# A change to a kernel

A Trainium2 kernel in raw Bass. Each change is traced through the code before it is run; then its result is given, and at the end why.

## The inputs

From the reference program:

~~~python
kernel_name = 'mk_gnn_preln_d4_gnn_r8_64db58'
~~~

The reference program's inputs, by name, type and shape:

~~~text
x: float32 [12500, 128]
src: int32 [200000]
dst: int32 [200000]
edge_weight: float32 [200000]
node_vec1: float32 [12500, 1]
L0_gnn_W1: float32 [128, 256]
L0_gnn_b1: float32 [256]
L0_gnn_W2: float32 [256, 128]
L0_gnn_b2: float32 [128]
L1_gnn_W: float32 [128, 128]
L1_gnn_b: float32 [128]
L2_gnn_W: float32 [128, 128]
L2_gnn_b: float32 [128]
L3_gnn_Wf: float32 [256, 1]
L3_gnn_bf: float32 [1]
L3_gnn_f_gamma: float32 [1]
L3_gnn_f_beta: float32 [1]
L3_gnn_Wg: float32 [4, 256, 32]
L3_gnn_bg: float32 [4, 32]
L3_gnn_g_gamma: float32 [4, 32]
L3_gnn_g_beta: float32 [4, 32]
L3_gnn_n_gamma: float32 [128]
L3_gnn_n_beta: float32 [128]
~~~

## The kernel

This version passes the check below. Parts that the changes do not touch are left out, as marked.

~~~python
from contextlib import ExitStack
import concourse.bass as bass
import concourse.mybir as mybir
P = 128
F = 128
HALF = 16
BODY = 2 * HALF
CW = 7
ACW = F + 2
PSLOTS = 4
LN_EPS = 1e-5
NORM_EPS = 1e-12
BN_EPS = 1e-5
TINY = 1e-30
class Steps:
    def __init__(self, eng, sem, start, per_round):
        self.eng, self.sem, self.start, self.n, self.per_round = eng, sem, start, 0, per_round
    def __call__(self, ins):
        self.n += 1
        ins.then_inc(self.sem, 1)
        self.eng.wait_ge(self.sem, self.start + self.n)
    def end(self):
        assert self.n == self.per_round, self.n
def gnn_kernel(nc, x, src, dst, edge_weight, node_vec1, L0_W1, L0_b1, L0_W2, L0_b2, L1_W, L1_b, L2_W, L2_b,
# ... lines 25 to 34 left out
    ROUNDS = -(-(NT + NW) // BODY)
    NI = ROUNDS * BODY
    HALVES = 2 * ROUNDS
    TROWS = NI - NW
    NTAB = NI + BODY
    CHUNKS = NW // CW
    assert CHUNKS * CW == NW and NI % P == 0 and TROWS >= NT
    IG = NI // P
# ... lines 43 to 47 left out
    SCW = F + 1
    ctx = ExitStack()
    with ctx:
# ... lines 51 to 61 left out
        ptable = dram("ptable", [NPAD, ACW])
        zrows = dram("zrows", [HALVES, P, HALF * ACW])
# ... lines 64 to 66 left out
        acc = sb("acc", [P, NW + 1, ACW])
        acc_flat = acc[:].rearrange("p w f -> p (w f)")
        ring = sb("ring", [P, BODY, ACW])
# ... lines 70 to 72 left out
        zbuf = sb("zbuf", [P, HALF, ACW + SCW])
# ... lines 74 to 79 left out
        ones = sb("ones", [P, P])
# ... lines 81 to 92 left out
        w_z = sb("w_z", [P, 2, SCW])
        b1c = sb("b1c", [P, HM])
        rows = sb("rows", [1, 12, SCW])
        B2, BL1, BL2, BGF, GAMMA, BETA, NGAMMA, NBETA, RT0, RT1, RT2, RT3 = range(12)
        wide = sb("wide", [P, 4, SCW])
# ... lines 98 to 102 left out
        bank = [ctx.enter_context(nc.psum_tensor(f"bank{b}", [P, 512], f32)) for b in range(8)]
        gathered = [sem(f"gathered{u}") for u in range(BODY)]
        gathers = [CHUNKS // 2] * (2 * CW) + [IG] * 3 + [0] * (BODY - 2 * CW - 3)
# ... lines 106 to 127 left out
        s_dlrow, s_tr, s_kept, s_dlout = (sem(n) for n in ("dl_row", "transposed", "tables_kept", "dl_out"))
# ... lines 129 to 141 left out
        item_t = small[:, 9, 0:IG].bitcast(i32)
        item_off = small[:, 10, 0:IG // 2 + 1].bitcast(i16)[:, 0:IG]
# ... lines 144 to 152 left out
        le = work[:, 2:4, :].rearrange("p b c -> p (b c)")[:, 0:IG * NW].rearrange("p (g w) -> p g w", g=IG)
# ... lines 154 to 156 left out
        with nc.Block() as block:
            @block.gpsimd
            def _(pool):
                nc.gpsimd.memset(pads.bitcast(i32)[:, 0:P], 0)
                nc.gpsimd.memset(pads.bitcast(i32)[:, P:2 * P], FAR).then_inc(s_pad, 1)
                nc.gpsimd.memset(xs[:, NW - 1, :], 0.0).then_inc(s_pad, 1)
                nc.gpsimd.memset(node_w[:], 0.0).then_inc(s_pad, 1)
                for m in (ident[:], shift, wrap, first):
                    nc.gpsimd.memset(m, 0.0).then_inc(s_act, 1)
                nc.gpsimd.memset(ones[:], 1.0)
                nc.gpsimd.memset(eps_ln[:], LN_EPS)
                pool.wait_ge(s_act, 4)
                for m, base, step, cm in ((ident[:], 0, -1, 1), (shift, -1, -1, 1), (wrap, P - 1, -1, P), (first, 0, 0, 1)):
                    nc.gpsimd.affine_select(out=m, in_=m, compare_op=ALU.not_equal, fill=1.0, base=base,
                                            pattern=[[step, P]], channel_multiplier=cm)
                kw = dict(allow_small_or_imprecise_dtypes=True)
                nc.gpsimd.iota(iota_col[:], [[1, P]], base=0, channel_multiplier=0, **kw)
                nc.gpsimd.iota(iota_row[:], [[0, 1]], base=0, channel_multiplier=1, **kw)
                nc.gpsimd.iota(node_id[:], [[P, NW + 1]], base=0, channel_multiplier=1, **kw)
                nc.gpsimd.iota(item_id[:, 0:IG], [[P, IG]], base=0, channel_multiplier=1, **kw)
                nc.gpsimd.iota(wplus1[:, 0:NW], [[1, NW]], base=1, channel_multiplier=0, **kw).then_inc(s_const, 1)
                with pool.Fori(0, CHUNKS // 2) as i:
                    for b in range(2):
                        pool.wait_ge(s_dve, 1 + SEARCH * i + (b + 1) * (CW + 1))
                        pool.sem_inc(s_act, 1)
                        for k in range(CW):
                            pool.indirect_dma_start(
                                out=found_i[:, b, k, :], out_offset=None, in_=dst_rows,
                                in_offset=bass.IndirectOffsetOnAxis(ap=tile_idx[:, b * CW + k:b * CW + k + 1], axis=0),
                            ).then_inc(gathered[b * CW + k], 16)
                with pool.Fori(0, IG) as g:
                    pool.wait_ge(s_dve, MERGED + 2 * g + 1)
                    pool.sem_inc(s_act, 1)
                    for k, rows_of in enumerate((src_rows, dst_rows, ew_rows)):
                        o = got[:, k, :]
                        pool.indirect_dma_start(
                            out=o if k == 2 else o.bitcast(i32), out_offset=None, in_=rows_of,
# ... lines 194 to 199 stand in the diff
                                        (ew_rows, edge_weight, pads[:, 0:P])):
                    sp.dma_start(rows_of[0:NT - 1, :], a[0:full].rearrange("(t e) -> t e", e=P)).then_inc(s_rows, 16)
                    sp.dma_start(rows_of[NT - 1:NT, 0:ETAIL], a[full:E].rearrange("(t e) -> t e", t=1)).then_inc(s_rows, 16)
                    if ETAIL < P:
                        sp.dma_start(rows_of[NT - 1:NT, ETAIL:P], pad[0:1, ETAIL:P]).then_inc(s_rows, 16)
                    else:
                        sp.dma_start(rows_of[NT:NT + 1, :], pad[0:1, :]).then_inc(s_rows, 16)
                    sp.dma_start(rows_of[NT:TROWS, :], pad[0:TROWS - NT, :]).then_inc(s_rows, 16)
                sp.wait_ge(s_rows, 12 * 16)
                sp.dma_start(last_i, dst_rows[:, P - 1:P].rearrange("t o -> o t")).then_inc(s_last, 16)
                sp.wait_ge(s_wout, 1)
                sp.dma_start(item_win.rearrange("(g p) -> p g", p=P), item_off).then_inc(s_win, 16)
                sp.wait_ge(s_win, 16)
                sp.dma_start(win_tab[:], item_win.rearrange("(o i) -> o i", o=1)).then_inc(s_win, 16)
                sp.wait_ge(s_added, PSLOTS)
                sp.dma_start(dl_rows[NI:NTAB, :], no_dst).then_inc(s_win, 16)
                with sp.Fori(0, IG) as g:
                    sp.wait_ge(s_dlrow, g + 1)
# ... lines 218 to 224 stand in the diff
                act.dma_start(xs[:, 0:NW - 1, :], x[0:(NW - 1) * P, :].rearrange("(w p) f -> p w f", p=P)).then_inc(s_x, 16)
                act.dma_start(xs[0:TAIL, NW - 1, :], x[(NW - 1) * P:N, :]).then_inc(s_x, 16)
                loads = [
                    (w1[:], L0_W1), (w2[:], L0_W2.rearrange("(m p) f -> p m f", p=P)),
                    (wload[:, 0, :], L1_W), (wload[:, 1, :], L2_W), (b1c[:], L0_b1.rearrange("(m p) -> p m", p=P)),
                    (rows[:, B2, 0:F], L0_b2.rearrange("(o f) -> o f", o=1)),
                    (rows[:, BL1, 0:F], L1_b.rearrange("(o f) -> o f", o=1)),
                    (rows[:, BL2, 0:F], L2_b.rearrange("(o f) -> o f", o=1)),
                    (rows[:, BGF, 0:F], bg.rearrange("(o h) k -> o (h k)", o=1)),
                    (rows[:, BGF, F:SCW], bf.rearrange("(o f) -> o f", o=1)),
                    (rows[:, GAMMA, 0:F], g_gamma.rearrange("(o h) k -> o (h k)", o=1)),
                    (rows[:, GAMMA, F:SCW], f_gamma.rearrange("(o f) -> o f", o=1)),
                    (rows[:, BETA, 0:F], g_beta.rearrange("(o h) k -> o (h k)", o=1)),
                    (rows[:, BETA, F:SCW], f_beta.rearrange("(o f) -> o f", o=1)),
                    (rows[:, NGAMMA, 0:F], n_gamma.rearrange("(o f) -> o f", o=1)),
                    (rows[:, NBETA, 0:F], n_beta.rearrange("(o f) -> o f", o=1)),
                    (node_w[:, 0:NW - 1], node_vec1[0:(NW - 1) * P, :].rearrange("(w p) o -> p (w o)", p=P)),
                    (node_w[0:TAIL, NW - 1:NW], node_vec1[(NW - 1) * P:N, :]),
                ]
                for part in range(2):
                    loads.append((w_z[:, part, 0:F].rearrange("p (h k) -> p h k", h=NH),
                                  Wg[:, part * F:(part + 1) * F, :].rearrange("h d k -> d h k")))
                    loads.append((w_z[:, part, F:SCW], Wf[part * F:(part + 1) * F, :]))
                for to, of in loads:
                    act.dma_start(to, of).then_inc(s_weights, 16)
                act.wait_ge(s_weights, 16 * len(loads))
                act.wait_ge(s_x, 32)
                act.wait_ge(s_pe, 1)
                nc.scalar.copy(w_l1[:], bank[6][:, 0:F])
                nc.scalar.copy(w_l2[:], bank[6][:, F:2 * F])
                act.wait_ge(s_dve, SEARCHED + 3)
                nc.scalar.activation(deg_r, deg, ACT.Sqrt).then_inc(s_cnt, 1)
                with act.Fori(0, IG) as g:
# ... lines 258 to 263 left out
            def _(dve):
# ... lines 265 to 269 left out
                nc.vector.memset(acc[:, :, F + 1:ACW], 0.0)
# ... lines 271 to 281 left out
                with dve.Fori(0, CHUNKS // 2) as i:
                    step = Steps(dve, s_dve, 1 + SEARCH * i, SEARCH)
                    for b in range(2):
                        w0 = (2 * i + b) * CW
                        for k in range(CW):
                            step(nc.vector.tensor_scalar(junk16, last_b, dyn(node_id, w0 + k, 1), 0.0, ALU.is_lt, ALU.add,
                                                         accum_out=dyn(tile_cnt, w0 + k, 1)))
                        step(nc.vector.tensor_scalar(tile_idx[:, b * CW:(b + 1) * CW], dyn(tile_cnt, w0, CW), 0.0, None, ALU.add))
                    for b in range(2):
                        w0 = (2 * i + b) * CW
                        for k in range(CW):
                            dve.wait_ge(gathered[b * CW + k], 16 * i + 16)
                        step(nc.vector.tensor_copy(found[:, b], found_i[:, b]))
                        step(nc.vector.tensor_tensor(lower[:, b], found[:, b],
                                                     dyn(node_id, w0, CW).unsqueeze(2).to_broadcast([P, CW, F]), ALU.is_lt))
                        step(nc.vector.tensor_reduce(in_tile[:, b * CW:(b + 1) * CW], lower[:, b], AX.X, ALU.add))
                        step(nc.vector.scalar_tensor_tensor(dyn(row_ptr, w0, CW), dyn(tile_cnt, w0, CW), float(P),
                                                            in_tile[:, b * CW:(b + 1) * CW], ALU.mult, ALU.add))
                    step.end()
                step = Steps(dve, s_dve, SEARCHED, MERGED - SEARCHED)
                nc.vector.memset(row_ptr[:, NW:NW + 1], float(E))
                step(nc.vector.memset(tile_cnt[:, NW:NW + 1], float(E // P)))
                dve.wait_ge(s_pe, 2)
                step(nc.vector.tensor_tensor(deg, bank[4][:, 0:NW], row_ptr[:, 0:NW], ALU.subtract))
                nc.vector.tensor_scalar(no_edges[:], deg, 0.0, None, ALU.is_equal)
                step(nc.vector.tensor_scalar(deg, deg, 1.0, None, ALU.add))
                step(nc.vector.tensor_tensor(bound[:, 0:NW], bank[5][:, 0:NW], wplus1[:, 0:NW], ALU.add))
                step(nc.vector.tensor_tensor(le, bound[:, 0:NW].unsqueeze(1).to_broadcast([P, IG, NW]),
                                             item_id[:, 0:IG].unsqueeze(2).to_broadcast([P, IG, NW]), ALU.is_le))
                step(nc.vector.tensor_reduce(item_w[:, 0:IG], le, AX.X, ALU.add))
                nc.vector.tensor_scalar(item_w128[:, 0:IG], item_w[:, 0:IG], float(P), None, ALU.mult)
                nc.vector.tensor_scalar(item_off, item_w[:, 0:IG], float(ACW), None, ALU.mult).then_inc(s_wout, 1)
                step(nc.vector.tensor_tensor(item_t, item_id[:, 0:IG], item_w[:, 0:IG], ALU.subtract))
                step.end()
                with dve.Fori(0, IG) as g:
# ... lines 317 to 323 stand in the diff
                    dve.wait_ge(gathered[2 * CW + 2], 16 * g + 16)
                    step(nc.vector.tensor_scalar(dyn(dl_tab, g * P, P), bank[1][:, 0:P], 0.0, None, ALU.add))
                    step.end()
                step = Steps(dve, s_dve, MERGED + 2 * IG, 1)
                dve.wait_ge(s_cnt, 1)
                step(nc.vector.reciprocal(dinv[:], deg_r))
            @block.tensor
            def _(pe):
                pe.wait_ge(s_const, 1)
                pe.wait_ge(s_weights, 16 * 22)
                nc.tensor.transpose(bank[6][:, 0:F], wload[:, 0, :], ident[:])
                nc.tensor.transpose(bank[6][:, F:2 * F], wload[:, 1, :], ident[:]).then_inc(s_pe, 1)
                pe.wait_ge(s_lastc, 1)
                for c in range(0, TROWS, 512):
                    n = min(512, TROWS - c)
                    nc.tensor.matmul(bank[c // 512][:, 0:n], ones[0:1, :], last_f[:, c:c + n], start=True, stop=True).then_inc(s_lastb, 1)
                pe.wait_ge(s_dve, SEARCHED + 1)
                nc.tensor.matmul(bank[4][:, 0:NW], shift, row_ptr[:, 0:NW], start=True, stop=False)
                nc.tensor.matmul(bank[4][:, 0:NW], wrap, row_ptr[:, 1:NW + 1], start=False, stop=True)
                nc.tensor.matmul(bank[5][:, 0:NW], first, tile_cnt[:, 1:NW + 1], start=True, stop=True).then_inc(s_pe, 1)
                with pe.Fori(0, IG) as g:
                    pe.wait_ge(s_kept, 2 * g + 1)
                    pe.wait_ge(s_dlrow, g + 1)
                    pe.wait_ge(s_dve, MERGED + 2 * g + 1)
                    pe.wait_ge(gathered[2 * CW + 2], 16 * g + 16)
                    nc.tensor.transpose(bank[0][:, 0:P], got_f[:, 0, :], ident[:])
                    nc.tensor.transpose(bank[1][:, 0:P], got_f[:, 1, :], ident[:])
                    nc.tensor.transpose(bank[0][:, 2 * P:3 * P], got[:, 2, :], ident[:]).then_inc(s_tr, 1)
        PSPLIT = [(0, 4), (4, CW)]
        std, rstd = small[:, 0, 0:CW], small[:, 1, 0:CW]
        def layernorm_steps(dve, step, w0, s_root, roots, scale, to, tmp):
            dve.sem_inc(s_tick, 1)
            for k in range(CW):
                last = nc.vector.bn_stats(stats[:, k, :], windows(xs, w0 + k).rearrange("p w f -> p (w f)"))
            step(last)
            dve.sem_inc(s_tick, 1)
# ... lines 360 to 382 left out
        def linear_chunk(of_t, w, brow, s_lin):
            for b, (k0, k1) in enumerate(PSPLIT):
                for k in range(k0, k1):
                    o = bank[2 + b][:, (k - k0) * F:(k - k0 + 1) * F]
                    nc.tensor.matmul(o, of_t[:, k * F:(k + 1) * F], w, start=True, stop=False)
                    last = nc.tensor.matmul(o, ones[0:1, :], rows[:, brow, 0:F], start=False, stop=True)
# ... lines 389 to 394 left out
        def store_table(sp, c, s_table):
            sp.sem_inc(s_tick, 1)
            sp.dma_start(node_rows(table, c), windows(acc, c * CW, CW)).then_inc(s_table, 16)
        def stage_indices(h, q):
            nc.scalar.copy(idx_stage[:, h, :], dyn(src_tab, q * HALF, HALF)).then_inc(s_staged, 1)
        def gather_rounds(pool, no, tab, slots):
            with pool.Fori(0, ROUNDS) as i:
                for h in range(2):
                    pool.wait_ge(s_staged, no * (HALVES + 2) + 2 * i + h + 1)
                    pool.sem_inc(s_tick, 1)
# ... lines 405 to 409 left out
        def item_windows(q, engine):
            _, vals = nc.values_load_multi_w_load_instructions(
                win_tab[0:1, bass.ds(q * HALF, HALF)], engines=[engine], min_val=0, max_val=NW * ACW,
                skip_runtime_bounds_check_because="an item's window is one of the windows")
            return vals
        def pass_over_edges(no, weighted, count_weights):
            items0 = no * NI
            cols = F + 1 if count_weights else F
            with nc.Block() as block:
# ... lines 419 to 422 left out
                def _(act):
                    stage_indices(0, 0)
                    stage_indices(1, 1)
                    with act.Fori(0, ROUNDS) as i:
                        for h in range(2):
                            act.wait_ge(s_added, PSLOTS + items0 + BODY * i + (h + 1) * HALF)
                            act.sem_inc(s_tick, 1)
# ... lines 430 to 452 left out
                def _(pe):
                    with pe.Fori(0, ROUNDS) as i:
                        for h in range(2):
                            pe.wait_ge(s_onehot, no * (HALVES + 1) + 2 * i + h + 1)
# ... lines 457 to 467 left out
        s_v, s_root, s_table, s_mask = (sem(n) for n in ("ln0_steps", "ln0_root", "ln0_table", "ln0_mask"))
        with nc.Block() as block:
            @block.vector
            def _(dve):
                nc.vector.tensor_tensor(deg_r, dinv[:], is_node[:], ALU.mult).then_inc(s_mask, 1)
                dve.wait_ge(s_mask, 1)
                with dve.Fori(0, CHUNKS) as c:
                    step = Steps(dve, s_v, LN_STEPS * c, LN_STEPS)
# ... lines 476 to 479 left out
                with act.Fori(0, CHUNKS) as c:
                    act.wait_ge(s_v, LN_STEPS * c + 2)
                    layernorm_root(s_root)
            @block.sync
            def _(sp):
                with sp.Fori(0, CHUNKS) as c:
                    sp.wait_ge(s_v, LN_STEPS * (c + 1))
                    store_table(sp, c, s_table)
                sp.wait_ge(s_table, 16 * CHUNKS)
        pass_over_edges(0, weighted=False, count_weights=True)
        s_v, s_tr, s_kept, s_hid, s_h1, s_lin, s_table, s_root = (sem(n) for n in (
            "mlp_steps", "mlp_transposed", "mlp_kept", "mlp_hidden", "mlp_relu", "mlp_out", "mlp_table", "mlp_root"))
        HC = CC // 2
        with nc.Block() as block:
            @block.vector
            def _(dve):
                step = Steps(dve, s_v, 0, 4)
                step(nc.vector.tensor_scalar(deg, acc[:, 0:NW, F], TINY, None, ALU.max))
                dve.wait_ge(s_root, 1)
                step(nc.vector.reciprocal(dinv2[:], deg_r))
                step(nc.vector.tensor_scalar(deg, acc[:, 0:NW, F], 0.0, None, ALU.is_gt))
                step(nc.vector.tensor_tensor(dinv2[:], dinv2[:], deg, ALU.mult))
                step.end()
                with dve.Fori(0, CHUNKS) as c:
                    step = Steps(dve, s_v, 4 + 2 * c, 2)
                    y = chunk(work[:, 0, :])
                    step(nc.vector.tensor_tensor(y, windows(acc, c * CW, CW), over_f(dyn(dinv, c * CW, CW)), ALU.mult))
                    dve.wait_ge(s_lin, c + 1)
                    for b, (k0, k1) in enumerate(PSPLIT):
                        last = nc.vector.tensor_tensor(windows(acc, c * CW + k0, k1 - k0), chunk(bank[6 + b][:, 0:(k1 - k0) * F]),
                                                       over_f(dyn(dinv, c * CW + k0, k1 - k0), k1 - k0), ALU.mult)
                    step(last)
                    step.end()
            @block.tensor
# ... lines 514 to 520 stand in the diff
                        for j in range(2):
                            last = nc.tensor.matmul(bank[2 + 2 * m + j][:, 0:HC], w1[:, m * P:(m + 1) * P],
                                                    work[:, 1, j * HC:(j + 1) * HC], start=True, stop=True)
                    last.then_inc(s_hid, 1)
                    pe.wait_ge(s_h1, c + 1)
                    for b, (k0, k1) in enumerate(PSPLIT):
                        for k in range(k0, k1):
                            for m in range(HM):
                                last = nc.tensor.matmul(bank[6 + b][:, (k - k0) * F:(k - k0 + 1) * F],
                                                        work[:, 2 + m, k * F:(k + 1) * F], w2[:, m, :],
                                                        start=(m == 0), stop=(m == HM - 1))
                    last.then_inc(s_lin, 1)
            @block.scalar
            def _(act):
                act.wait_ge(s_v, 1)
                nc.scalar.activation(deg_r, deg, ACT.Sqrt).then_inc(s_root, 1)
                with act.Fori(0, CHUNKS) as c:
                    act.wait_ge(s_tr, c + 1)
                    keep_transposed(work[:, 1, :], s_kept)
                    act.wait_ge(s_hid, c + 1)
                    for m in range(HM):
                        for j in range(2):
                            last = nc.scalar.activation(work[:, 2 + m, j * HC:(j + 1) * HC], bank[2 + 2 * m + j][:, 0:HC],
                                                        ACT.Relu, bias=b1c[:, m:m + 1])
                    last.then_inc(s_h1, 1)
            @block.sync
            def _(sp):
                with sp.Fori(0, CHUNKS) as c:
                    sp.wait_ge(s_v, 4 + 2 * c + 2)
                    store_table(sp, c, s_table)
                sp.wait_ge(s_table, 16 * CHUNKS)
        pass_over_edges(1, weighted=False, count_weights=False)
        s_v, s_root, s_table, s_tot, s_wide, s_zero = (sem(n) for n in (
            "l1_steps", "l1_root", "l1_table", "l1_total", "l1_wide", "l1_zero"))
        zero_row = work[:, 3, 0:F]
        L1_STEPS = 3 + LN_STEPS
        with nc.Block() as block:
            @block.vector
            def _(dve):
                dve.wait_ge(s_wide, 1)
                step = Steps(dve, s_v, 0, 1)
                step(nc.vector.tensor_copy(wide[:, 0, 0:F], bank[1][:, 0:F]))
                with dve.Fori(0, CHUNKS) as c:
                    step = Steps(dve, s_v, 1 + L1_STEPS * c, L1_STEPS)
# ... lines 565 to 571 left out
                dve.wait_ge(s_table, 16 * CHUNKS)
# ... lines 573 to 575 left out
            def _(pool):
                nc.gpsimd.memset(zero_row, 0.0).then_inc(s_zero, 1)
                pool.wait_ge(s_tot, CHUNKS + 1)
                pool.wait_ge(s_table, 16 * CHUNKS)
                nc.gpsimd.memset(acc[:, NW // 2:NW, 0:F], 0.0)
            @block.tensor
            def _(pe):
                nc.tensor.matmul(bank[1][:, 0:F], ones[0:1, :], rows[:, B2, 0:F], start=True, stop=True).then_inc(s_wide, 1)
                pe.wait_ge(s_zero, 1)
                nc.tensor.matmul(bank[0][:, 0:F], ones[:], zero_row, start=True, stop=False, skip_group_check=True)
                with pe.Fori(0, CHUNKS) as c:
                    pe.wait_ge(s_v, 1 + L1_STEPS * (c + 1))
                    for k in range(CW):
                        last = nc.tensor.matmul(bank[0][:, 0:F], ones[:], windows(acc, c * CW + k).rearrange("p w f -> p (w f)"),
                                                start=False, stop=False, skip_group_check=True)
                    last.then_inc(s_tot, 1)
                nc.tensor.matmul(bank[0][:, 0:F], ones[:], zero_row, start=False, stop=True, skip_group_check=True).then_inc(s_tot, 1)
# ... lines 593 to 598 left out
            def _(sp):
                with sp.Fori(0, CHUNKS) as c:
                    sp.wait_ge(s_v, 1 + L1_STEPS * (c + 1))
                    store_table(sp, c, s_table)
                sp.wait_ge(s_table, 16 * CHUNKS)
        pass_over_edges(2, weighted=False, count_weights=False)
        s_v, s_root, s_table, s_sq, s_norm, s_tr, s_kept, s_lin, s_mask = (sem(n) for n in (
# ... lines 606 to 608 left out
        with nc.Block() as block:
            @block.vector
            def _(dve):
                nc.vector.tensor_tensor(deg_r, dinv2[:], is_node[:], ALU.mult).then_inc(s_mask, 1)
                dve.wait_ge(s_mask, 1)
                with dve.Fori(0, CHUNKS) as c:
                    step = Steps(dve, s_v, L2_STEPS * c, L2_STEPS)
# ... lines 616 to 645 left out
            @block.sync
            def _(sp):
                with sp.Fori(0, CHUNKS) as c:
                    sp.wait_ge(s_v, L2_STEPS * (c + 1))
                    store_table(sp, c, s_table)
                sp.wait_ge(s_table, 16 * CHUNKS)
        pass_over_edges(3, weighted=True, count_weights=False)
        s_v, s_root, s_table, s_tr, s_kept, s_lin, s_proj, s_pkept, s_zero = (sem(n) for n in (
            "l3_steps", "l3_root", "l3_table", "l3_transposed", "l3_kept", "l3_linear", "l3_projected", "l3_pkept", "l3_zero"))
        L3_STEPS = 4 + LN_STEPS
        ZSPLIT = [(k, min(k + 3, CW)) for k in range(0, CW, 3)]
        pstage = ring[:, 0:CW, :]
        with nc.Block() as block:
            @block.vector
            def _(dve):
                with dve.Fori(0, CHUNKS) as c:
                    step = Steps(dve, s_v, L3_STEPS * c, L3_STEPS)
                    y, h, xc = chunk(work[:, 0, :]), chunk(work[:, 2, :]), windows(xs, c * CW, CW)
                    step(nc.vector.tensor_tensor(y, windows(acc, c * CW, CW), over_f(dyn(dinv2, c * CW, CW)), ALU.mult))
                    dve.wait_ge(s_lin, c + 1)
                    add_linear(step, c * CW)
                    layernorm_steps(dve, step, c * CW, s_root, c + 1, is_node, h, y)
                    step(nc.vector.tensor_tensor(xc, xc, h, ALU.add))
                    dve.wait_ge(s_proj, c + 1)
                    for b, (k0, k1) in enumerate(ZSPLIT):
                        last = nc.vector.tensor_scalar(acc[:, bass.ds(c * CW + k0, k1 - k0), 0:SCW],
                                                       bank[5 + b][:, 0:(k1 - k0) * SCW].rearrange("p (w f) -> p w f", f=SCW),
                                                       0.0, None, ALU.add)
                    step(last)
                    step.end()
            @block.tensor
            def _(pe):
                with pe.Fori(0, CHUNKS) as c:
# ... lines 679 to 685 stand in the diff
                    pe.wait_ge(s_kept, 2 * c + 2)
                    for part in range(2):
                        for b, (k0, k1) in enumerate(ZSPLIT):
                            for k in range(k0, k1):
                                last = nc.tensor.matmul(bank[2 + 3 * part + b][:, (k - k0) * SCW:(k - k0 + 1) * SCW],
                                                        work[:, 1, k * F:(k + 1) * F], w_z[:, part, :], start=True, stop=True)
# ... lines 692 to 697 stand in the diff
                    act.wait_ge(s_v, L3_STEPS * c + 2 + 2)
                    layernorm_root(s_root)
# ... lines 700 to 716 stand in the diff
        items0 = no * NI
        dl_wide = work[:].rearrange("p a c -> p (a c)")[:, 0:HALF * P]
        onehot_t = onehot[:].rearrange("p (h u) f -> p h (u f)", h=2)
        z_stats = bank[7]
        zero_stats = work[:].rearrange("p a c -> p (a c)")[:, HALF * P:HALF * P + ACW + SCW]
        in_win = sc16[:, 0:2, :]
        low = sc16[:, 2, :]
        with nc.Block() as block:
            @block.gpsimd
            def _(pool):
                nc.gpsimd.memset(zero_stats, 0.0).then_inc(s_zero, 1)
                gather_rounds(pool, no, ptable, ring)
            @block.sync
            def _(sp):
# ... lines 731 to 736 stand in the diff
                        q = 2 * i + h
                        sp.wait_ge(s_onehot, no * (HALVES + 1) + q + 1)
                        load_dst(q + 1)
# ... lines 740 to 746 stand in the diff
                def build(h, q):
                    dve.wait_ge(s_dl, 16 * (q + 1))
                    nc.vector.tensor_scalar(onehot_t[:, h, :], dl_wide, iota_row[:], None, ALU.is_equal)
                    d = dyn(dl_tab, q * HALF, HALF)
                    nc.vector.tensor_scalar(low, d, 0.0, None, ALU.is_ge).then_inc(s_in, 1)
                    dve.wait_ge(s_in, q + 1)
                    nc.vector.scalar_tensor_tensor(in_win[:, h, :], d, float(P), low, ALU.is_lt, ALU.mult).then_inc(s_onehot, 1)
                build(0, 0)
# ... lines 755 to 763 stand in the diff
                            dve.wait_ge(s_prod, items0 + n + 1)
                            dve.wait_ge(gathered[s], 16 * gathers[s] + 16 * i + 16)
                            nc.vector.tensor_tensor(zbuf[:, u, 0:ACW], bank[u % PSLOTS][:, 0:ACW], ring[:, s, :], ALU.add).then_inc(s_added, 1)
# ... lines 767 to 773 stand in the diff
                                     start=False, stop=False, skip_group_check=True).then_inc(s_stat, 1)
                with pe.Fori(0, ROUNDS) as i:
                    for h in range(2):
                        pe.wait_ge(s_onehot, no * (HALVES + 1) + 2 * i + h + 1)
                        at = item_windows(2 * i + h, PE)
                        for u in range(HALF):
                            pe.wait_ge(s_added, items0 + BODY * i + h * HALF + u + 1)
                            nc.tensor.matmul(bank[u % PSLOTS][:, 0:ACW], onehot_t[:, h, u * P:(u + 1) * P],
                                             acc_flat[:, bass.ds(at[u], ACW)], start=True, stop=True).then_inc(s_prod, 1)
                            if u >= 2:
                                summed(i, h, u - 2)
                        for u in range(HALF - 2, HALF):
                            summed(i, h, u)
                nc.tensor.matmul(z_stats[0:1, 0:ACW + SCW], ones[:, 0:1], zero_stats, start=False, stop=True, skip_group_check=True)
            @block.scalar
            def _(act):
                stage_indices(0, 0)
                stage_indices(1, 1)
                with act.Fori(0, ROUNDS) as i:
                    for h in range(2):
                        for u in range(HALF):
                            act.wait_ge(s_added, PSLOTS + items0 + BODY * i + h * HALF + u + 1)
                            nc.scalar.activation(zbuf[:, u, ACW:ACW + SCW], zbuf[:, u, 0:SCW], ACT.Square).then_inc(s_sq, 1)
                        stage_indices(h, 2 * i + h + 2)
        for u in range(BODY):
            gathers[u] += ROUNDS
        s_v, s_root, s_wide = (sem(n) for n in ("bn_steps", "bn_root", "bn_wide"))
        mean, var, scale_r, shift_r = (rows[:, k, :] for k in (RT0, RT1, RT2, RT3))
        with nc.Block() as block:
            @block.vector
            def _(dve):
                step = Steps(dve, s_v, 0, 12)
                step(nc.vector.tensor_scalar(mean, z_stats[0:1, 0:SCW], 1.0 / E, None, ALU.mult))
                step(nc.vector.tensor_scalar(var, z_stats[0:1, ACW:ACW + SCW], 1.0 / E, None, ALU.mult))
# ... lines 808 to 818 left out
                step(nc.vector.tensor_copy(wide[:, 0:2, :], bank[6][:, 0:2 * SCW].rearrange("p (a f) -> p a f", a=2)))
                step.end()
                nc.vector.memset(acc[:, 0:NW // 2, 0:SCW], 0.0)
                nc.vector.memset(zbuf[:, :, F:SCW], 1.0)
            @block.gpsimd
            def _(pool):
                nc.gpsimd.memset(acc[:, NW // 2:NW + 1, 0:SCW], 0.0)
            @block.scalar
            def _(act):
                act.wait_ge(s_v, 5)
                nc.scalar.activation(var, var, ACT.Sqrt, bias=eps_ln[0:1, :]).then_inc(s_root, 1)
            @block.tensor
            def _(pe):
                pe.wait_ge(s_v, 11)
                nc.tensor.matmul(bank[6][:, 0:2 * SCW], ones[0:1, :], rows[:, RT2:RT3 + 1, :].rearrange("p a f -> p (a f)"),
                                 start=True, stop=True).then_inc(s_wide, 1)
        s_z = [sem(f"msg_z{h}") for h in range(2)]
        s_v, s_scaled, s_th, s_ex, s_t = (sem(n) for n in (
            "msg_steps", "msg_scaled", "msg_tanh_score", "msg_exp", "msg_tanh"))
        no = 5
        items0 = no * NI
        z_in = ring[:].rearrange("p (h u) f -> p h u f", h=2)
        zn = work[:].rearrange("p a c -> p (a c)")[:, 0:HALF * F].rearrange("p (u f) -> p u f", f=F)
        t = zbuf[:, :, ACW:ACW + F]
        M_STEPS = 5
        oh0 = no * (HALVES + 1)
        with nc.Block() as block:
            @block.sync
            def _(sp):
                def load_z(h, q):
                    sp.sem_inc(s_tick, 1)
                    sp.dma_start(z_in[:, h], zrows[bass.ds(q, 1), :, :].rearrange("o p (u f) -> p (o u) f", f=ACW)).then_inc(s_z[h], 16)
                load_z(0, 0)
# ... lines 852 to 858 stand in the diff
            @block.gpsimd
# ... lines 860 to 866 stand in the diff
            @block.scalar
            def _(act):
# ... lines 869 to 886 stand in the diff
                        step(nc.vector.scalar_tensor_tensor(sc16[:, 2, :], sc16[:, 1, :], 1.0, sc16[:, 0, :], ALU.add, ALU.mult))
                        dve.wait_ge(s_ex, q + 1)
                        step(nc.vector.tensor_tensor(sc16[:, 4, :], sc16[:, 3, :], z_in[:, h, :, SCW], ALU.mult))
                        dve.wait_ge(s_scaled, q + 1)
                        step(nc.vector.tensor_tensor(zn, zn, over_w(wide[:, 1, 0:F], HALF), ALU.add))
                        for u in range(HALF):
                            last = nc.vector.tensor_scalar(onehot[:, h * HALF + u, :], iota_col[:], dyn(dl_tab, q * HALF + u, 1),
                                                           sc16[:, 4, u:u + 1], ALU.is_equal, ALU.mult)
                        last.then_inc(s_onehot, 1)
                        dve.wait_ge(s_t, q + 1)
                        step(nc.vector.scalar_tensor_tensor(zbuf[:, :, 0:F], t, 1.0, zn, ALU.add, ALU.mult))
                        step.end()
                        at = item_windows(q, DVE)
                        for u in range(HALF):
                            n = BODY * i + h * HALF + u
                            dve.wait_ge(s_prod, items0 + n + 1)
                            dve.wait_ge(s_added, PSLOTS + items0 + n)
                            a = acc_flat[:, bass.ds(at[u], SCW)]
                            nc.vector.tensor_tensor(a, a, bank[u % PSLOTS][:, 0:SCW], ALU.add).then_inc(s_added, 1)
            @block.tensor
            def _(pe):
                with pe.Fori(0, ROUNDS) as i:
# ... lines 909 to 915 stand in the diff
                                             start=True, stop=True).then_inc(s_prod, 1)
        s_v, s_tot, s_sq, s_root, s_wide, s_zero, s_out = (sem(n) for n in (
            "end_steps", "end_total", "end_square", "end_root", "end_wide", "end_zero", "end_out"))
        TOP = CHUNKS * 4
        MID = TOP + 1
        LOW = MID + CHUNKS * 2
        with nc.Block() as block:
            @block.vector
            def _(dve):
                with dve.Fori(0, CHUNKS) as c:
                    step = Steps(dve, s_v, 4 * c, 4)
                    hc = windows(acc, c * CW, CW)
                    den = small[:, 0, 0:CW]
                    step(nc.vector.tensor_tensor(den, acc[:, bass.ds(c * CW, CW), F], dyn(no_edges, c * CW, CW), ALU.add))
                    step(nc.vector.reciprocal(den, den))
                    step(nc.vector.tensor_scalar(den, den, 0.5, None, ALU.mult))
                    step(nc.vector.tensor_tensor(hc, hc, over_f(den), ALU.mult))
                    step.end()
                step = Steps(dve, s_v, TOP, 1)
                dve.wait_ge(s_tot, CHUNKS + 1)
                step(nc.vector.tensor_scalar(wide[:, 0, 0:F], bank[0][:, 0:F], 1.0 / N, None, ALU.mult))
                with dve.Fori(0, CHUNKS) as c:
                    step = Steps(dve, s_v, MID + 2 * c, 2)
                    hc = windows(acc, c * CW, CW)
                    step(nc.vector.tensor_tensor(hc, hc, over_w(wide[:, 0, 0:F]), ALU.subtract))
                    step(nc.vector.tensor_tensor(hc, hc, over_f(dyn(is_node, c * CW, CW)), ALU.mult))
                    step.end()
                step = Steps(dve, s_v, LOW, 4)
                dve.wait_ge(s_tot, 2 * CHUNKS + 2)
                step(nc.vector.tensor_scalar(wide[:, 1, 0:F], bank[1][:, 0:F], 1.0 / N, None, ALU.mult))
                dve.wait_ge(s_root, 1)
                step(nc.vector.reciprocal(wide[:, 1, 0:F], wide[:, 1, 0:F]))
                dve.wait_ge(s_wide, 1)
# ... lines 949 to 951 left out
                with dve.Fori(0, CHUNKS) as c:
                    step = Steps(dve, s_v, LOW + 4 + 3 * c, 3)
# ... lines 954 to 962 left out
            def _(act):
                with act.Fori(0, CHUNKS) as c:
                    act.wait_ge(s_v, MID + 2 * c + 2)
                    act.sem_inc(s_tick, 1)
                    act.wait_ge(s_tot, CHUNKS + 1 + c)
                    act.sem_inc(s_tick, 1)
# ... lines 969 to 972 left out
            def _(pe):
                for b in range(2):
                    last = nc.tensor.matmul(bank[2][:, b * F:(b + 1) * F], ones[0:1, :], rows[:, NGAMMA + b, 0:F], start=True, stop=True)
                last.then_inc(s_wide, 1)
                pe.wait_ge(s_zero, 1)
                for b in range(2):
                    nc.tensor.matmul(bank[b][:, 0:F], ones[:], zero_row, start=True, stop=False, skip_group_check=True)
                    with pe.Fori(0, CHUNKS) as c:
# ... lines 981 to 984 left out
                        for k in range(CW):
                            of = windows(acc, c * CW + k).rearrange("p w f -> p (w f)") if b == 0 else work[:, 0, k * F:(k + 1) * F]
                            last = nc.tensor.matmul(bank[b][:, 0:F], ones[:], of, start=False, stop=False, skip_group_check=True)
                        last.then_inc(s_tot, 1)
                    nc.tensor.matmul(bank[b][:, 0:F], ones[:], zero_row, start=False, stop=True, skip_group_check=True).then_inc(s_tot, 1)
            @block.sync
            def _(sp):
                with sp.Fori(0, CHUNKS - 1) as c:
                    sp.wait_ge(s_v, LOW + 4 + 3 * c + 3)
                    sp.sem_inc(s_tick, 1)
# ... lines 995 to 1017 left out
~~~

## The check

Each version is built for the chip and then run in the instruction-level simulator with its race detector on. The run must end, and the outputs must be finite and agree with the reference within bounds. A version can fail by a data race, a semaphore race, a deadlock, NaN or inf, wrong values, a read of memory that it has not written, or a refusal by the build. The simulator fills memory that was never written with NaN and refuses most reads of bytes that still belong to an earlier tile.

## Change 1, to the kernel above

~~~diff
--- before.py
+++ after.py
@@ -194,6 +194,7 @@
                             in_offset=bass.IndirectOffsetOnAxis(ap=tcol, axis=0)).then_inc(gathered[2 * CW + k], 16)
             @block.sync
             def _(sp):
+                sp.sem_inc(s_dlout, 16)
                 sp.wait_ge(s_pad, 3)
                 full = (NT - 1) * P
                 for rows_of, a, pad in ((dst_rows, dst, pads.bitcast(i32)[:, P:2 * P]), (src_rows, src, pads.bitcast(i32)[:, 0:P]),
@@ -218,7 +219,7 @@
                     sp.sem_inc(s_tick, 1)
                     sp.dma_start(dl_rows[bass.ds(g * P, P), :], got_f[:, 1, :]).then_inc(s_dlout, 16)
                 sp.wait_ge(s_win, 48)
-                sp.wait_ge(s_dlout, 16 * IG)
+                sp.wait_ge(s_dlout, 16 * IG + 16)
             @block.scalar
             def _(act):
                 act.wait_ge(s_pad, 3)
@@ -317,7 +318,7 @@
                     step = Steps(dve, s_dve, MERGED + 2 * g, 2)
                     step(nc.vector.tensor_scalar(tcol, dyn(item_t, g, 1), 0, None, ALU.add))
                     dve.wait_ge(gathered[2 * CW + 1], 16 * g + 16)
-                    dve.wait_ge(s_dlout, 16 * g)
+                    dve.wait_ge(s_dlout, 16 * g + 16)
                     nc.vector.tensor_scalar(got_f[:, 1, :], got[:, 1, :].bitcast(i32), dyn(item_w128, g, 1), None,
                                             ALU.subtract).then_inc(s_dlrow, 1)
                     dve.wait_ge(s_tr, g + 1)
@@ -514,7 +515,6 @@
             def _(pe):
                 with pe.Fori(0, CHUNKS) as c:
                     pe.wait_ge(s_v, 4 + 2 * c + 1)
-                    pe.wait_ge(s_h1, c)
                     transpose_chunk(chunk(work[:, 0, :]), s_tr)
                     pe.wait_ge(s_kept, c + 1)
                     for m in range(HM):
@@ -679,7 +679,7 @@
                     pe.wait_ge(s_v, L3_STEPS * c + 1)
                     transpose_chunk(chunk(work[:, 0, :]), s_tr)
                     pe.wait_ge(s_kept, 2 * c + 1)
-                    pe.wait_ge(s_pkept, c)
+                    pe.wait_ge(s_pkept, c + 1)
                     linear_chunk(work[:, 1, :], w_l2[:], BL2, s_lin)
                     pe.wait_ge(s_v, L3_STEPS * c + 2 + LN_STEPS)
                     transpose_chunk(chunk(work[:, 2, :]), s_tr)
@@ -692,6 +692,7 @@
                     last.then_inc(s_proj, 1)
             @block.scalar
             def _(act):
+                act.sem_inc(s_pkept, 1)
                 with act.Fori(0, CHUNKS) as c:
                     act.wait_ge(s_tr, 2 * c + 1)
                     keep_transposed(work[:, 1, :], s_kept)
@@ -700,17 +701,18 @@
                     act.wait_ge(s_tr, 2 * c + 2)
                     keep_transposed(work[:, 1, :], s_kept)
                     act.wait_ge(s_proj, c + 1)
-                    act.wait_ge(s_table, 16 * c)
+                    act.wait_ge(s_table, 16 * c + 16)
                     for b, (k0, k1) in enumerate(ZSPLIT):
                         nc.scalar.copy(pstage[:, k0:k1, 0:SCW], bank[2 + b][:, 0:(k1 - k0) * SCW].rearrange("p (w f) -> p w f", f=SCW))
                     nc.scalar.copy(pstage[:, :, SCW], dyn(node_w, c * CW, CW)).then_inc(s_pkept, 1)
             @block.sync
             def _(sp):
+                sp.sem_inc(s_table, 16)
                 with sp.Fori(0, CHUNKS) as c:
-                    sp.wait_ge(s_pkept, c + 1)
+                    sp.wait_ge(s_pkept, c + 2)
                     sp.sem_inc(s_tick, 1)
                     sp.dma_start(node_rows(ptable, c), pstage).then_inc(s_table, 16)
-                sp.wait_ge(s_table, 16 * CHUNKS)
+                sp.wait_ge(s_table, 16 * CHUNKS + 16)
         s_dl, s_in, s_sq, s_stat, s_zout, s_zero = (sem(n) for n in (
             "z_dst", "z_in_window", "z_square", "z_stat", "z_out", "z_zero"))
         no = 4
@@ -731,6 +733,7 @@
                 def load_dst(q):
                     sp.sem_inc(s_tick, 1)
                     sp.dma_start(dl_wide, dl_rows[bass.ds(q * HALF, HALF), :].rearrange("i e -> (i e)").partition_broadcast(P)).then_inc(s_dl, 16)
+                sp.sem_inc(s_zout, 16)
                 load_dst(0)
                 with sp.Fori(0, ROUNDS) as i:
                     for h in range(2):
@@ -740,7 +743,7 @@
                         sp.wait_ge(s_added, PSLOTS + items0 + (q + 1) * HALF)
                         sp.sem_inc(s_tick, 1)
                         sp.dma_start(zrows[bass.ds(q, 1), :, :].rearrange("o p (u f) -> p (o u) f", f=ACW), zbuf[:, :, 0:ACW]).then_inc(s_zout, 16)
-                sp.wait_ge(s_zout, 16 * HALVES)
+                sp.wait_ge(s_zout, 16 * HALVES + 16)
                 sp.wait_ge(s_dl, 16 * (HALVES + 1))
             @block.vector
             def _(dve):
@@ -755,9 +758,9 @@
                 with dve.Fori(0, ROUNDS) as i:
                     for h in range(2):
                         q = 2 * i + h
-                        dve.wait_ge(s_stat, q * HALF)
+                        dve.wait_ge(s_stat, q * HALF + 1)
                         build(1 - h, q + 1)
-                        dve.wait_ge(s_zout, 16 * q)
+                        dve.wait_ge(s_zout, 16 * q + 16)
                         for u in range(HALF):
                             n = BODY * i + h * HALF + u
                             s = h * HALF + u
@@ -767,7 +770,7 @@
             @block.tensor
             def _(pe):
                 pe.wait_ge(s_zero, 1)
-                nc.tensor.matmul(z_stats[0:1, 0:ACW + SCW], ones[:, 0:1], zero_stats, start=True, stop=False, skip_group_check=True)
+                nc.tensor.matmul(z_stats[0:1, 0:ACW + SCW], ones[:, 0:1], zero_stats, start=True, stop=False, skip_group_check=True).then_inc(s_stat, 1)
                 def summed(i, h, u):
                     pe.wait_ge(s_sq, BODY * i + h * HALF + u + 1)
                     nc.tensor.matmul(z_stats[0:1, 0:ACW + SCW], in_win[:, h, u:u + 1], zbuf[:, u, :],
@@ -852,7 +855,7 @@
                 load_z(1, 1)
                 with sp.Fori(0, ROUNDS - 1) as i:
                     for h in range(2):
-                        sp.wait_ge(s_v, M_STEPS * (2 * i + h) + M_STEPS)
+                        sp.wait_ge(s_v, 1 + M_STEPS * (2 * i + h) + M_STEPS)
                         sp.sem_inc(s_tick, 1)
                         sp.wait_ge(s_scaled, 2 * i + h + 1)
                         load_z(h, 2 * i + h + 2)
@@ -860,7 +863,7 @@
             def _(pool):
                 with pool.Fori(0, ROUNDS) as i:
                     for h in range(2):
-                        pool.wait_ge(s_v, M_STEPS * (2 * i + h))
+                        pool.wait_ge(s_v, 1 + M_STEPS * (2 * i + h))
                         pool.sem_inc(s_tick, 1)
                         pool.wait_ge(s_z[h], 16 * i + 16)
                         nc.gpsimd.tensor_tensor(zn, z_in[:, h, :, 0:F], over_w(wide[:, 0, 0:F], HALF), ALU.mult).then_inc(s_scaled, 1)
@@ -869,18 +872,19 @@
                 with act.Fori(0, ROUNDS) as i:
                     for h in range(2):
                         q = 2 * i + h
-                        act.wait_ge(s_v, M_STEPS * q + 1)
+                        act.wait_ge(s_v, M_STEPS * q + 3)
                         nc.scalar.activation(sc16[:, 1, :], sc16[:, 0, :], ACT.Tanh, scale=0.5).then_inc(s_th, 1)
-                        act.wait_ge(s_v, M_STEPS * q + 2)
+                        act.wait_ge(s_v, M_STEPS * q + 3)
                         nc.scalar.activation(sc16[:, 3, :], sc16[:, 2, :], ACT.Exp, scale=0.5).then_inc(s_ex, 1)
-                        act.wait_ge(s_v, M_STEPS * q + 4)
+                        act.wait_ge(s_v, M_STEPS * q + 5)
                         nc.scalar.activation(t, zn, ACT.Tanh, scale=0.5).then_inc(s_t, 1)
             @block.vector
             def _(dve):
+                dve.sem_inc(s_v, 1)
                 with dve.Fori(0, ROUNDS) as i:
                     for h in range(2):
                         q = 2 * i + h
-                        step = Steps(dve, s_v, M_STEPS * q, M_STEPS)
+                        step = Steps(dve, s_v, 1 + M_STEPS * q, M_STEPS)
                         dve.wait_ge(s_z[h], 16 * i + 16)
                         step(nc.vector.tensor_scalar(sc16[:, 0, :], z_in[:, h, :, F], wide[:, 0, F:SCW], wide[:, 1, F:SCW], ALU.mult, ALU.add))
                         dve.wait_ge(s_th, q + 1)
@@ -909,7 +913,7 @@
                     for h in range(2):
                         q = 2 * i + h
                         pe.wait_ge(s_onehot, oh0 + q + 1)
-                        pe.wait_ge(s_v, M_STEPS * q + 5)
+                        pe.wait_ge(s_v, M_STEPS * q + 6)
                         for u in range(HALF):
                             pe.wait_ge(s_added, items0 + BODY * i + h * HALF + u + 1)
                             nc.tensor.matmul(bank[u % PSLOTS][:, 0:SCW], onehot[:, h * HALF + u, :], zbuf[:, u, 0:SCW],
~~~

### Trace

1. The hunks, in order.
   - 194: SP adds `sp.sem_inc(s_dlout, 16)`.
   - 218: SP's final s_dlout wait becomes `16 * IG + 16`.
   - 317: DVE's s_dlout wait becomes `16 * g + 16` (guards got_f[:, 1]).
   - 514: PE loses `pe.wait_ge(s_h1, c)` in the MLP block (work rows, banks 2-7).
   - 679: PE's s_pkept wait becomes `c + 1` (bank 2 onward).
   - 692: ACT adds `act.sem_inc(s_pkept, 1)`.
   - 700: ACT's s_table wait gains 16; SP adds 16 to s_table; SP's s_pkept wait becomes `c + 2`; SP's final wait gains 16 (pstage).
   - 731/740: SP adds 16 to s_zout and raises the final wait.
   - 755: DVE's waits on s_stat gain 1 and on s_zout gain 16 (onehot, zbuf).
   - 767: the opening z_stats matmul increments s_stat.
   - 852/860: SP's and Pool's s_v waits gain 1.
   - 869: three ACT waits on s_v go from +1, +2, +4 to +3, +3, +5; DVE adds 1 to s_v and `Steps` starts at `1 + M_STEPS * q`.
   - 909: PE's s_v wait goes from +5 to +6.

2. s_dlout. SP raises it to 16 before anything else. At g = 0 DVE waits for 16 and passes. DVE writes got_f[:, 1] and raises s_dlrow to 1, and SP then issues the store with `.then_inc(s_dlout, 16)`, which makes 32. At g = 1 DVE waits for 32, the full count of store 0. The last trip waits for 16 * IG, which is IG - 1 stores plus the credit. The final wait, 16 * IG + 16, covers all IG stores. Could a partial count of a later store stand in for an earlier one? Store g is issued only after s_dlrow reaches g + 1, and that increment follows DVE's wait for store g - 1, so only one store is in flight. The threshold shift matches the credit.

3. The removed MLP wait. `pe.wait_ge(s_h1, c)` stood before transpose_chunk. Which accesses did it order? ACT's Relu reads banks 2-5 and writes work rows 2 and 3, ending with s_h1. In trip c - 1 PE already runs `pe.wait_ge(s_h1, c + 1)`, which with that trip's index means s_h1 >= c. PE's waits are in its own program order, so at trip c the value is already at least c. At trip 0 the removed wait was for 0. At trip 1 the wait for 1 was already met before trip 0's w2 matmuls. It was redundant.

4. s_pkept in the l3 block. ACT's credit makes it 1. PE trip 0 waits for 1 and passes. The copies of trip 0 make it 2. PE trip 1 waits for 2, and SP trip 0 waits for `c + 2` = 2. SP trip 1 waits for 3, after trip 1's copies. Can the credit release SP early? SP's lowest threshold is 2, so it needs a copy. The relation to pstage and to banks 2-4 is as before.

5. l3 s_table. SP's credit makes 16. ACT trip 0 waits for 16 and passes, and SP then stores, making 32. ACT trip 1 waits for 32, so pstage is rewritten only after store 0 has landed. The last wait, 16 * CHUNKS + 16, covers every store. One store is in flight at a time, since ACT's copies gate the next. Closed by `act.wait_ge(s_table, 16 * c + 16)`.

6. s_zout. Credit 16. DVE at q = 0 waits for 16; store 0 gives 32; DVE at q = 1 waits for 32 before overwriting zbuf. The end value is 16 * HALVES + 16. It balances.

7. s_stat. The opening matmul now adds 1, and each `summed` adds 1. DVE at q = 0 waits for 1, and PE reaches that matmul after s_zero, which Pool raises without waiting on DVE. At q = 1 DVE waits for 17, which is the opening matmul plus the 16 of half 0. Matmuls complete in program order, so 17 does mean all of those. Does PE need anything from DVE before its opening matmul? Only s_zero, so no cycle arises. The later meaning is exact.

8. The msg block. DVE's credit puts s_v at 1. Step k of half q, by `Steps(dve, s_v, 1 + M_STEPS * q, M_STEPS)`, brings it to 1 + 5q + k. The five steps are (1) the sc16[:, 0] tensor_scalar, (2) the sc16[:, 2] scalar_tensor_tensor, (3) the sc16[:, 4] product, (4) the zn add, and (5) the zbuf write. Consumers:
   - Pool waits for 1 + 5q, all of the previous half: right.
   - SP waits for 1 + 5q + 5: right.
   - PE waits for 5q + 6, step 5: right.
   - ACT's Exp waits for 5q + 3, step 2: it reads sc16[:, 2], right.
   - ACT's second Tanh waits for 5q + 5, step 4: it reads zn, right.
   - ACT's first Tanh waits for 5q + 3. It reads sc16[:, 0], written by step 1, which is 5q + 2.

9. Is that first wait merely late, or does it close a cycle? At q = 0, s_v = 1. DVE waits on s_z[0] >= 16 (load_z(0, 0) is issued without a dependence on s_v), runs step 1, and s_v = 2. DVE's next line is `dve.wait_ge(s_th, q + 1)`, that is s_th >= 1, standing before step 2. The only increment of s_th is `.then_inc(s_th, 1)` on ACT's first Tanh. ACT stands before it at `act.wait_ge(s_v, M_STEPS * q + 3)`, s_v >= 3. Reaching 3 needs step 2, and step 2 needs s_th.

10. Can something else raise s_v to 3? This s_v is the fresh "msg_steps" semaphore, and it is incremented only by the DVE credit and by `step`. Pool raises s_scaled, SP raises s_z, PE raises s_prod, and ACT raises s_th, s_ex and s_t. So s_v stays at 2 and s_th at 0. PE stays on its s_onehot wait, since DVE's onehot build comes later, and SP stays at s_v >= 6. Before the change the wait was for 1, step 1, which had no cycle.

11. Weighing. The printed earlier hunks shift threshold and credit together, and the removed s_h1 wait was implied. The msg block stops at q = 0 on every schedule: ACT needs the second DVE step, and that step needs ACT's first Tanh. The forecast is a deadlock there, with no fault found ahead of it in the printed lines.

Verdict before the run: it deadlocks (chance of passing: 2 in 100).

### Result

The version deadlocked.

~~~text
DeadlockException: Deadlock detected!
simulate(): machine quiescent with 8 timeline(s) still parked — deadlock:
  Core 0: DVE waits for ACT, ACT waits for DVE.
  The program has branches, so an instruction said to be still to come may never run.
  Core 0: DVE is stuck at I-7341 (TensorScalarPtr, kernel.py:891): msg_tanh_score (Sem204) is 0 and must be >= 1. ACT I-7294 (Activation, kernel.py:876) would add 1, but ACT is stuck at it; 1 more instruction would add to it.
  Core 0: ACT is stuck at I-7294 (Activation, kernel.py:876): msg_steps (Sem202) is 2 and must be >= 3. DVE I-7330 (TensorScalarPtr, kernel.py:889) adds 1 on each pass of its loop, and DVE is stuck in that loop at I-7341; 9 more instructions would add to it.
  Core 0: PL is stuck at I-7275 (EventSemaphore, just before kernel.py:869): msg_steps (Sem202) is 2 and must be >= 6. DVE I-7330 (TensorScalarPtr, kernel.py:889) adds 1 on each pass of its loop, and DVE is stuck in that loop at I-7341; 9 more instructions would add to it.
  Core 0: SP is stuck at I-7218 (EventSemaphore): msg_steps (Sem202) is 2 and must be >= 6. DVE I-7330 (TensorScalarPtr, kernel.py:889) adds 1 on each pass of its loop, and DVE is stuck in that loop at I-7341; 9 more instructions would add to it.
  Core 0: PE is stuck at I-9031 (FusedRegOps, just before kernel.py:919): onehot_built (Sem133) is 525 and must be >= 526. DVE I-7460 (TensorScalarPtr, kernel.py:897) would add 1
~~~

## Trying a fix

Step 9 found this: ACT's first Tanh (I-7294) needs msg_steps >= 3 and finds 2, while DVE's I-7341 needs msg_tanh_score >= 1 and finds 0. The Tanh's wait must count only the credit and the first DVE step, 2 at `q` = 0.

~~~diff
--- before.py
+++ after.py
@@ -873,5 +873,5 @@
                     for h in range(2):
                         q = 2 * i + h
-                        act.wait_ge(s_v, M_STEPS * q + 3)
+                        act.wait_ge(s_v, M_STEPS * q + 2)
                         nc.scalar.activation(sc16[:, 1, :], sc16[:, 0, :], ACT.Tanh, scale=0.5).then_inc(s_th, 1)
                         act.wait_ge(s_v, M_STEPS * q + 3)
~~~

At `M_STEPS * q + 2` the first Tanh starts once `sc16[:, 0, :]` is written, raises `s_th` and lets DVE take its second step. The waits at +3, +5 and +6 already match the credit. No semaphore total changes. The remaining risk is a fault after DVE's first step in the msg block, hidden by the stop; the printed thresholds show none. Chance of passing: 95 in 100.

The patched version passed the check.

The run confirms that, with `M_STEPS * q + 2` before the first Tanh, the msg block runs to its end and the outputs agree with the reference; the patched version was not run on a chip. The patch cures the cycle and adds no order beyond the step that writes the Tanh's input. It keeps every credit and the removed `s_h1` wait, and takes back only the extra 1 in this threshold. The hunks passed together, and no run tested one of them alone.

## Why change 1 failed

For each wait to count the same steps as before, a credit of 1 moves each threshold on that semaphore by exactly 1; this wait moved by 2, from `M_STEPS * q + 1`. The rule comes from the code's own counting. Before the change, the old threshold matched DVE's first step, which needs nothing from the Tanh. A chip would be harmed too: every further increment of either semaphore stands behind one of the two waits, and the Trainium skill's page Debugging Trainium Hangs names an unsatisfiable set of waits as a cause of hangs.

The trace in hindsight. The forecast was right, and by the real cause. Step 9 decided it, step 8 had located the odd threshold, and step 10 shut out other increments of s_v. The first run shows that execution reached the msg block. The patched version, which changes only this wait, passed, so the shifts of s_dlout, s_pkept, s_table, s_zout and s_stat and the removed s_h1 wait hold together in the simulator. Steps 2 to 7 argue from printed waits and increments; the deadlock itself does not rest on them, but the statement that no fault lies ahead of it does.

To carry over. When a credit is added to a step semaphore and every threshold is shifted, check each wait against the step that writes its operand. A wait shifted by one too many deadlocks if the next step itself waits for the instruction behind it.
